# A change to a kernel

A Trainium2 kernel in raw Bass. Each change is traced through the code before it is run; then its result is given, and at the end why.

## The inputs

The reference program's inputs, by name, type and shape:

~~~text
x: float32 [4096, 128]
adj: float32 [4096, 4096]
L0_gnn_W1: float32 [128, 16]
L0_gnn_W2: float32 [16, 128, 128]
L0_gnn_b: float32 [16, 128]
L0_ffn_W_fx: float32 [512, 128]
L0_ffn_b_fx: float32 [512]
L0_ffn_W_x: float32 [512, 128]
L0_ffn_b_x: float32 [512]
L0_ffn_W_slice: float32 [64, 64]
L0_ffn_b_slice: float32 [64]
L0_ffn_temperature: float32 [1, 8, 1, 1]
L0_ffn_hy_in_w: float32 [1168, 512]
L0_ffn_hy_conv_w: float32 [640, 3]
L0_ffn_hy_conv_b: float32 [640]
L0_ffn_hy_dt_bias: float32 [8]
L0_ffn_hy_A_log: float32 [8]
L0_ffn_hy_D: float32 [8]
L0_ffn_hy_fcD_w: float32 [8, 512]
L0_ffn_hy_norm_w: float32 [512]
L0_ffn_hy_out_w: float32 [512, 512]
L0_ffn_out_w: float32 [128, 512]
L0_ffn_out_b: float32 [128]
L1_gnn_x2: float32 [4096, 128]
L1_gnn_eps1: float32 [1]
L1_gnn_eps2: float32 [1]
L1_gnn_W1: float32 [3, 128, 128]
L1_gnn_b1: float32 [3, 128]
L1_gnn_W2: float32 [3, 128, 128]
L1_gnn_b2: float32 [3, 128]
L1_gnn_Wm: float32 [128, 256]
L1_gnn_bm: float32 [128]
L1_ffn_Wr: float32 [128, 8]
L1_ffn_br: float32 [8]
L1_ffn_ln_g: float32 [8, 128]
L1_ffn_ln_b: float32 [8, 128]
L1_ffn_W1: float32 [8, 128, 512]
L1_ffn_b1: float32 [8, 512]
L1_ffn_W2: float32 [8, 512, 128]
L1_ffn_b2: float32 [8, 128]
~~~

## The kernel

This version passes the check below. Parts that the changes do not touch are left out, as marked.

~~~python
import concourse.bass as bass
from concourse import mybir
from contextlib import ExitStack
F32 = mybir.dt.float32
F32R = mybir.dt.float32r
I32 = mybir.dt.int32
ALU = mybir.AluOpType
ACT = mybir.ActivationFunctionType
AX = mybir.AxisListType.X
P = 128
N = 4096
D = 128
BW = 512
NB = N // BW
NT = N // P
TB = BW // P
UJ = 2
NU = NT // UJ
UW = UJ * BW
RING = 4
LEAD = 3
KG = 16
HEADS, HP, G = 8, 64, 64
HG = HEADS * G
HB = HG // P
DI = HEADS * HP
NIN = 2 * DI + 2 * 64 + 2 * HEADS
E = 8
HID = 512
HC = HID // P
STEPS = E * HC
VBANKS = ((3, 4), (1, 7))
PE_TAIL = {0: "layer 0, first", 1: "layer 0, second", 2: "layer 1, first", 3: "layer 1, second", 4: "layer 2, first",
           5: "layer 2, second", 7: "merge", 9: "turn", 19: "turn back", 21: "route", 28: "turn weights"}
ACT_TAIL = {1: "layer 0, first", 2: "layer 0, second", 3: "layer 1, first", 4: "layer 1, second", 5: "layer 2, first",
            6: "layer 2, second", 20: "keep normed", 23: "exponentials", 30: "store weights"}
DVE_TAIL = {8: "merge", 10: "statistics", 12: "root", 14: "second variance", 15: "second root", 17: "norm", 22: "route",
            25: "choose", 29: "keep weights"}
TW = D + 1
EPS = 1e-5
CW = P + 8 * 64 + 64 + P + 64
def build_network(nc, A, out_t, scratch_xn, scratch_w):
    ctx = ExitStack()
    with ctx:
        sems = {}
        def sem(name):
            if name not in sems:
                sems[name] = ctx.enter_context(nc.semaphore(name))
            return sems[name]
        T = {}
        def overlay(nbytes, *groups):
            for group in groups:
                with ExitStack() as st:
                    for name, shape, dt in group:
                        T[name] = st.enter_context(nc.sbuf_tensor("t_" + name, shape, dt))
            ctx.enter_context(nc.sbuf_tensor(f"region_{groups[0][0][0]}", [P, nbytes // 4], F32))
# ... lines 57 to 76 left out
                [("raw", [P, RING, UW], F32), ("ah", [P, RING, UW], F32R), ("al", [P, RING, UW], F32R)],
                [("w2raw", [P, KG * D + KG], F32), ("wx", [P, HB, D], F32), ("wslt", [P, G], F32),
                 ("bxc", [P, HB], F32), ("bxb", [P, HB, P], F32), ("bsl", [P, G], F32),
                 ("tempb", [P, HEADS], F32)],
                [("hin", [P, 4, NIN], F32), ("hout", [P, 4, DI], F32), ("wfxt", [P, DI], F32),
                 ("outwt", [P, 4, D], F32), ("fcdt", [P, 4, HEADS], F32), ("convw", [P, 6, 4], F32),
                 ("normw", [P, 4], F32), ("bfx", [1, DI], F32), ("hvec", [P, 3, HEADS], F32),
                 ("hcst", [P, CW - P], F32), ("slices_t", [P, DI], F32), ("st_t", [P, 4, P], F32)],
                [("gel", [P, 4, BW], F32), ("geh", [P, 4, BW], F32R), ("gelo", [P, 4, BW], F32R),
                 ("xnr", [P, BW], F32), ("wy", [P, 2, BW], F32),
                 ("total", [P, BW], F32)])
        overlay(16384, [("res", [P, N], F32)])
        overlay(12544,
                [("wc", [P, HG], F32), ("cb", [P, HG], F32), ("sums", [P, HB, TW], F32),
                 ("pre", [P, BW], F32)],
                [("g1", [P, BW], F32), ("g2", [P, BW], F32), ("mlp", [P, 8, D], F32), ("unused", [P, 4], F32),
                 ("m1raw", [P, HID], F32), ("m2raw", [P, HID], F32)])
        for name, shape in [("ident", [P, P]), ("stat", [P, TB, 6]), ("mv", [P, TB, 2]), ("ve", [P, TB]),
                            ("lnv", [P, TB]), ("r0", [P, TB]), ("r1", [P, TB]), ("r2", [P, TB]),
                            ("rs", [P, TB]), ("itemp", [P, HEADS]), ("smx", [P, 4, HEADS]),
                            ("sden", [P, 4, HEADS]), ("pause", [P, 1])]:
            T[name] = ctx.enter_context(nc.sbuf_tensor("t_" + name, shape, F32))
        overlay(1792,
                [("outb", [P, 1], F32), ("bmc", [P, 1], F32), ("gbias", [P, 6], F32), ("epsb", [P, 2], F32),
                 ("lngb", [P, 2, E], F32), ("b1c", [P, STEPS], F32), ("wr", [P, E], F32),
                 ("brb", [P, E], F32), ("low", [P, 64], F32), ("b2c", [P, E], F32),
                 ("r3", [P, TB], F32), ("r4", [P, TB], F32), ("r5", [P, TB], F32), ("r6", [P, TB], F32),
                 ("r7", [P, TB], F32), ("r8", [P, TB], F32), ("rt", [P, TB, E], F32), ("rq", [P, TB], F32), ("rkg", [P, TB, E], F32), ("rke", [P, TB, E], F32)])
        (x_n, w2h, w2l, prod, part, acc, x0f, h_n, nmr, hth, htl, node, w1t, gb, wbf, wbh, wbl, sw_t, m1h, m1l, m2h, m2l,
         x0h, x0l, x2raw, hsc, xnh, xnl, mxh, mxl, term_t, lg, xn_n, xn_t, x2h, x2l, wb, raw, ah, al,
         w2raw, wx, wslt, bxc, bxb, bsl, tempb, hin, hout, wfxt, outwt, fcdt, convw, normw, bfx, hvec,
         hcst, slices_t, st_t, gel, geh, gelo, xnr, wy, total, res, wc, cb, sums, pre, g1, g2, mlp, _,
         m1raw, m2raw, ident, stat, mv, ve, lnv, r0, r1, r2, rs, itemp, smx, sden, pause, outb, bmc, gbias, epsb,
         lngb, b1c, wr, brb, low, b2c, r3, r4, r5, r6, r7, r8, rt, rq, rkg, rke) = T.values()
        ps = ctx.enter_context(nc.psum_tensor("ps", [P, 8, 512], F32))
        at = [0]
        def hs(n):
            at[0] += n
            return hsc[:, at[0] - n:at[0]]
        hden, hrden, hrr = hs(4), hs(4), hs(4)
        tn = hs(512).rearrange("p (b d) -> p b d", b=4)
        rrow = hs(512)
        xp = hs(6 * 66).rearrange("p (b t) -> p b t", b=6)
        xc = hs(384).rearrange("p (b t) -> p b t", b=6)
        xe = hs(384).rearrange("p (b t) -> p b t", b=6)
        xtd = hs(512).rearrange("p (b t) -> p b t", b=4)
        bt = hs(128)
# ... lines 124 to 140 left out
        XB, XNB = (g1, m1raw), (g2, m2raw)
# ... lines 142 to 144 left out
        MIXER = ["den", "rden", "norm", "slices_ps", "slices", "st_ps", "st", "in_ps", "pad", "tap0", "tap1", "tap2",
                 "exp", "plus", "recip", "silu", "x_ps", "dt_neg", "dt_exp", "dt_plus", "dt_ln", "dt", "dt_a", "dt_a_min",
                 "keep", "spread", "keep_ps", "scan", "skip", "xdt", "y_ps", "y",
                 "gated_raw", "square", "ms", "ms_ln", "ms_guess", "ms_n1", "ms_n2", "ms_root", "gated", "gated_ps",
                 "ygt", "ot_ps", "ott", "msl_ps", "msl"]
        def mixer_after(eng, step):
            eng.wait_ge(sem("mixer"), MIXER.index(step) + 1)
        def mixer_done(ins):
            ins.then_inc(sem("mixer"), 1)
        block = ctx.enter_context(nc.Block())
        def lo_sem(u):
            return sem("rest_pool") if u % 4 == 3 else sem("rest_dve")
        def lo_val(blk, u):
            return 4 * blk + u // 4 + 1 if u % 4 == 3 else 12 * blk + 3 * (u // 4) + u % 4 + 1
        def before(blk, u, n):
            return (blk, u - n) if u >= n else (None if isinstance(blk, int) and blk == 0 else (blk - 1, u - n + NU))
        def after(blk, u, n):
            return (blk, u + n) if u + n < NU else (blk + 1, u + n - NU)
        def split_act(act, blk, u):
            s = u % RING
            act.wait_ge(sem(f"raw_in{s}"), 16 * (4 * blk + u // 4 + 1))
            prev = before(blk, u, RING)
            if prev:
                act.wait_ge(sem("unit_used"), NU * prev[0] + prev[1] + 1)
            nc.scalar.activation(ah[:, s, :], raw[:, s, :], ACT.Copy).then_inc(sem("rounded"), 1)
        def split_rest(eng, which, blk, u):
            if (u % 4 == 3) != (which is nc.gpsimd):
                return
            s = u % RING
            eng.wait_ge(sem("rounded"), NU * blk + u + 1)
            which.tensor_tensor(al[:, s, :], raw[:, s, :], ah[:, s, :].bitcast(F32), ALU.subtract).then_inc(lo_sem(u), 1)
        def load_unit(sp, blk, ib, u):
            s = u % RING
            prev = before(blk, u, RING)
            if prev:
                sp.wait_ge(lo_sem(prev[1]), lo_val(*prev))
            sp.dma_start(raw[:, s, :], A["adjt"][ib, u]).then_inc(sem(f"raw_in{s}"), 16)
        def mm3(o, wh, wl, mh, ml, start, stop):
            nc.tensor.matmul(o, wh, mh, start=start, stop=False)
            nc.tensor.matmul(o, wh, ml, start=False, stop=False)
            return nc.tensor.matmul(o, wl, mh, start=False, stop=stop)
        def transposes(src, bank, name):
            for q in range(TB):
                last = nc.tensor.transpose(ps[:, bank, q * P:(q + 1) * P], src[:, q * P:(q + 1) * P], ident[:])
            last.then_inc(sem(name), 1)
        def own(ins, tag):
            return ins.then_inc(sem(tag + "_own"), 1)
        def own_step(dve, k, tag, per, n):
            dve.wait_ge(sem(tag + "_own"), per * k + n)
        def ln_stats(dve, k, src, tag, per=5):
            for q in range(TB):
                last = nc.vector.bn_stats(stat[:, q, :], src(q))
            own(last, tag)
            own_step(dve, k, tag, per, 1)
            nc.vector.memset(pause[:], 0.0)
            for q in range(TB):
                last = nc.vector.bn_aggr(mv[:, q, :], stat[:, q, :])
            own(last, tag)
            own_step(dve, k, tag, per, 2)
            nc.vector.tensor_scalar(ve[:], mv[:, :, 1], EPS, None, ALU.add).then_inc(sem(tag + "_ve"), 1)
        def ln_guess(act, k, tag, v, first):
            act.wait_ge(sem(tag + "_ve"), k + 1)
            nc.scalar.activation(lnv[:], v, ACT.Ln).then_inc(sem(tag + "_ln"), 1)
            act.wait_ge(sem(tag + "_ln"), k + 1)
            nc.scalar.activation(first, lnv[:], ACT.Exp, scale=-0.5).then_inc(sem(tag + "_guess"), 1)
        def ln_newton(dve, k, tag, v, first, t1, t2, root, own_tag=None, per=5, n=3):
            o = own_tag or tag
            dve.wait_ge(sem(tag + "_guess"), k + 1)
            own(nc.vector.scalar_tensor_tensor(t1, first, -0.5, first, ALU.mult, ALU.mult), o)
            own_step(dve, k, o, per, n)
            own(nc.vector.tensor_tensor(t2, t1, v, ALU.mult), o)
            own_step(dve, k, o, per, n + 1)
            own(nc.vector.scalar_tensor_tensor(root, t2, 1.5, first, ALU.add, ALU.mult), o)
            own_step(dve, k, o, per, n + 2)
        def ln_apply(src, dst, root, name):
            for q in range(TB):
                last = nc.vector.tensor_scalar(dst(q), src(q), mv[:, q, 0:1], root[:, q:q + 1], ALU.subtract, ALU.mult)
            last.then_inc(sem(name), 1)
        @block.sync
        def _(sp):
            def load(dst, src, name):
                sp.dma_start(dst, src).then_inc(sem(name), 16)
# ... lines 227 to 267 left out
            mixer_after(sp, "msl")
            def second(blk, ib, begin=0):
                for u in range(begin, NU):
                    load_unit(sp, blk, ib, u)
                    if u == 5:
                        if not isinstance(ib, int) or ib > 0:
                            sp.wait_ge(sem("m1_rest"), ib)
                            sp.wait_ge(sem("m2_rest"), ib)
                            sp.wait_ge(sem("b1_used"), ib)
                        load(m1raw[:], A["m1"][ib], "m_in")
                        load(m2raw[:], A["m2"][ib], "m_in")
            for u in range(RING):
                load_unit(sp, NB, 0, u)
            sp.wait_ge(sem("out_ps"), NB)
# ... lines 282 to 287 left out
            def load_block(b):
                if not isinstance(b, int) or b > 0:
                    sp.wait_ge(sem("wb_in"), 16 * b)
                    sp.wait_ge(sem("mx_rest"), b)
                sp.wait_ge(sem("xn_stored"), 16 * (b + 1))
                sp.wait_ge(sem("w_stored"), 16 * (b + 1))
                if not isinstance(b, int) or b > 1:
                    sp.wait_ge(sem("weighted"), E * (b - 1))
                load(xnr[:], scratch_xn[:, bass.ts(b, BW)], "xnr_in")
                load(wb[:, b % 2, :, :], scratch_w[:, bass.ts(b, BW)].partition_broadcast(P), "wb_in")
            def store_block(b):
                sp.wait_ge(sem("added"), (E - 1) * (b + 1))
                sp.dma_start(out_t[:, bass.ts(b, BW)], total[:]).then_inc(sem("out_done"), 16)
            sp.wait_ge(sem("unit_used"), 2 * NU * NB)
            load_block(0)
# ... lines 303 to 310 left out
        def _(pe):
# ... lines 312 to 326 left out
            def h_transposes(b):
                pe.wait_ge(sem("la_xn"), b + 1)
                if not isinstance(b, int) or b > 0:
                    pe.wait_ge(sem("node_ok"), b)
                transposes(h_n[:].rearrange("p a d -> p (a d)"), 0, "h_ps")
# ... lines 332 to 345 left out
                    def vector_pair():
                        if not isinstance(b, int) or b > 0 or q > 1:
                            pe.wait_ge(sem("acc_ok"), TB * b + q - 1)
                        for kc in (0, 1):
                            last = mm3(ps[:, VBANKS[q % 2][kc], :], hh, hl, w2h[:, kc * 512:(kc + 1) * 512],
                                       w2l[:, kc * 512:(kc + 1) * 512], True, True)
                        last.then_inc(sem("hw_dve"), 1)
                    def scalar_pair():
                        for kc in (2, 3):
                            if not isinstance(b, int) or b > 0 or q > 0:
                                pe.wait_ge(sem("prod_half" if kc == 2 else "prod_ok"), TB * b + q)
                            mm3(ps[:, 3 + kc, :], hh, hl, w2h[:, kc * 512:(kc + 1) * 512],
                                w2l[:, kc * 512:(kc + 1) * 512], True, True).then_inc(sem("hw_act"), 1)
# ... lines 359 to 480 left out
            def deslice(b, par):
                if not isinstance(b, int) or b >= 2:
                    pe.wait_ge(sem("x2_ok"), b - 1)
                for hb in range(HB):
                    last = nc.tensor.matmul(ps[:, par, :], msl[:, hb * D:(hb + 1) * D], sw_t[:, hb, bass.ts(b, BW)],
                                            start=(hb == 0), stop=(hb == HB - 1))
                last.then_inc(sem("out_ps"), 1)
            def x2_transposes(b, par, has_next2):
                pe.wait_ge(sem("x2_ok"), b + 1)
                if not isinstance(b, int) or b >= 2:
                    pe.wait_ge(sem("lc_xn"), b - 1)
                for q in range(TB):
                    last = nc.tensor.transpose(ps[:, 2 + par, q * P:(q + 1) * P], XB[par][:, q * P:(q + 1) * P], ident[:])
                last.then_inc(sem("x2n_ps"), 1)
                if has_next2:
                    deslice(b + 2, par)
# ... lines 497 to 505 left out
            def post2(slot, b):
                if 1 <= slot <= 3:
                    layer = slot - 1
                    pe.wait_ge(sem("g_ok"), 2 * (3 * b + layer) + 2)
                    nc.tensor.matmul(ps[:, 4, :], mlp[:, layer, :], g1[:], start=True, stop=True).then_inc(sem("mlp_ps"), 1)
                    nc.tensor.matmul(ps[:, 5, :], mlp[:, 3 + layer, :], g2[:], start=True, stop=True).then_inc(sem("mlp_ps"), 1)
                if slot == 4:
                    pe.wait_ge(sem("g_out"), 2 * b + 2)
                    pe.wait_ge(sem("b1_used"), b + 1)
                    nc.tensor.matmul(ps[:, 6, :], mlp[:, 6, :], g1[:], start=True, stop=False)
                    nc.tensor.matmul(ps[:, 6, :], mlp[:, 7, :], g2[:], start=False, stop=True).then_inc(sem("merge_ps"), 1)
                if slot == 5:
                    pe.wait_ge(sem("x3_ok"), b + 1)
# ... lines 519 to 526 left out
                if slot == 11:
                    pe.wait_ge(sem("x3t_ok"), b + 1)
                    pe.wait_ge(sem("b1_used"), min(b + 2, NB) if isinstance(b, int) else b + 2)
                    for q in range(TB):
                        last = nc.tensor.matmul(ps[:, 6, q * E:(q + 1) * E], g2[:, q * P:(q + 1) * P], wr[:], start=True, stop=True)
# ... lines 532 to 537 left out
            def expert_bias(e):
                pe.wait_ge(sem("m_in"), 32 * (e + 1))
                for hc in range(HC):
                    last = nc.tensor.matmul(ps[:, 6, 64 + hc:65 + hc], m1raw[:, hc * P:(hc + 1) * P],
                                            lngb[:, 1, bass.ts(e, 1)], start=True, stop=True)
                last.then_inc(sem("b1_ps"), 1)
            def pass2(blk, ib, first):
                for u in range(NU):
                    s = u % RING
                    if first:
                        pe.wait_ge(sem("xn_rest"), (UJ * u + UJ - 1) // TB + 1)
                    pe.wait_ge(lo_sem(u), lo_val(blk, u))
                    for j in range(UJ):
                        jt = u * UJ + j
# ... lines 552 to 560 left out
            pe.wait_ge(sem("x2_ok"), NB - 1)
            pe.wait_ge(sem("lc_xn"), NB - 1)
            pass2(NB, 0, True)
            pe.wait_ge(sem("x2_ok"), NB)
# ... lines 565 to 568 left out
            def tail(part):
# ... lines 570 to 578 left out
                if part == "merge":
                    pe.wait_ge(sem("g_out"), 2 * b + 2)
                    nc.tensor.matmul(bank, mlp[:, 6, :], g1[:], start=True, stop=False)
                    nc.tensor.matmul(bank, mlp[:, 7, :], g2[:], start=False, stop=True).then_inc(sem("merge_ps"), 1)
                if part == "turn":
                    pe.wait_ge(sem("x3_ok"), b + 1)
# ... lines 585 to 598 left out
            def up(b, k):
                e, hc = divmod(k, HC)
                if k >= 4 or not isinstance(b, int) or b > 0:
                    pe.wait_ge(sem("gelu_ok"), STEPS * b + k - 3)
                if k == 0:
                    pe.wait_ge(sem("mx_rest"), b + 1)
                cols = bass.ts(b, BW)
                w = slice(hc * P, (hc + 1) * P)
                mm3(ps[:, k % 4, :], m1h[:, e, w], m1l[:, e, w], mxh[:, cols], mxl[:, cols], True, True)\
                    .then_inc(sem("up_ps"), 1)
            def down(b, k):
                e, hc = divmod(k, HC)
                pe.wait_ge(sem("gelu_rest"), STEPS * b + k + 1)
                if hc == 0 and (not isinstance(b, int) or b > 0 or e >= 2):
                    pe.wait_ge(sem("weighted"), E * b + e - 1)
                mm3(ps[:, 4 + e % 2, :], m2h[:, e, hc, :], m2l[:, e, hc, :], geh[:, k % 4, :], gelo[:, k % 4, :],
                    hc == 0, hc == HC - 1).then_inc(sem("down_used"), 1)
            def experts(b, last_block, parts={}):
                for k in range(STEPS):
                    if k + 3 < STEPS:
                        up(b, k + 3)
                    elif not last_block:
                        up(b + 1, k + 3 - STEPS)
                    if k in parts:
                        tail(parts[k])
                    down(b, k)
            pe.wait_ge(sem("m1_rest"), E)
            pe.wait_ge(sem("m2_rest"), E)
            pe.wait_ge(sem("b1_used"), E)
            pe.wait_ge(sem("wt_ok"), NB - 1)
            pe.wait_ge(sem("g_ok"), 6 * (NB - 1) + 2)
            for k in range(3):
                up(0, k)
# ... lines 632 to 636 left out
        def _(act):
# ... lines 638 to 647 left out
            def h_norm(b):
                act.wait_ge(sem("la_shift"), b + 1)
                if not isinstance(b, int) or b > 0:
                    act.wait_ge(sem("h_ps"), b)
                for q in range(TB):
                    last = nc.scalar.activation(h_n[:, q, :], x_n[:, TB * b + q, :], ACT.Identity, bias=nmr[:, q:q + 1],
                                                scale=rs[:, q:q + 1])
                last.then_inc(sem("la_xn"), 1)
            def h_round(b, par):
                act.wait_ge(sem("h_ps"), b + 1)
                nc.scalar.activation(hth[:, par, :], ps[:, 0, :], ACT.Copy).then_inc(sem("ht_round"), 1)
            def x0_round(t, s):
                act.wait_ge(sem("x0_full"), t + 1)
                nc.scalar.activation(x0h[:, t, :], x0f[:, s, :], ACT.Copy).then_inc(sem("x0_round"), 1)
            def basis(b, par, has_next, has_next2):
                act.wait_ge(sem("node_ps"), b + 1)
                nc.scalar.activation(node[:, par].rearrange("p q k -> p (q k)"), ps[:, 0, 0:TB * KG], ACT.Copy)\
                    .then_inc(sem("node_ok"), 1)
                act.wait_ge(sem("node_ok"), b + 1)
                for q in range(TB):
# ... lines 668 to 670 left out
                    for i in range(8):
# ... lines 672 to 676 left out
                        if i % 4 == 3:
                            last.then_inc(sem("prod_ok" if i == 7 else "prod_half"), 1)
                    if not isinstance(b, int) or b > 0 or q >= 2:
                        x0_round(TB * b + q - 2, (q - 2) % TB)
# ... lines 681 to 702 left out
            def post1(slot, b):
                if slot == 1:
                    act.wait_ge(sem("x1_ok"), b + 1)
                    nc.scalar.activation(res[:, bass.ts(b, BW)], xn_t[:], ACT.Copy).then_inc(sem("res1_ok"), 1)
                if slot == 1:
                    ln_guess(act, b, "lb", ve[:], r0[:])
# ... lines 709 to 721 left out
            def pass1(ib, first, last):
                for u in range(NU):
                    nxt = after(ib, u, LEAD)
                    if u + LEAD < NU or not last:
                        split_act(act, *nxt)
                    if not first:
                        post1(u, ib - 1)
# ... lines 729 to 777 left out
            def post2(slot, b):
                if slot == 0:
                    act.wait_ge(sem("unit_used"), NU * NB + NU * (b + 1))
                    if not isinstance(b, int) or b > 0:
                        act.wait_ge(sem("xn_stored"), 16 * b)
                        act.wait_ge(sem("w_stored"), 16 * b)
                    nc.scalar.activation(g1[:], ps[:, 2 + b % 2, :], ACT.Copy, scale=epsb[:, 0:1]).then_inc(sem("g_ok"), 1)
                    nc.scalar.activation(g2[:], ps[:, b % 2, :], ACT.Copy, scale=epsb[:, 1:2]).then_inc(sem("g_ok"), 1)
                if 1 <= slot <= 3:
                    i = slot - 1
                    name = "g_out" if i == 2 else "g_ok"
                    act.wait_ge(sem("mlp_ps"), 6 * b + 2 * i + 1)
                    nc.scalar.activation(g1[:], ps[:, 4, :], ACT.Relu, bias=gbias[:, i:i + 1]).then_inc(sem(name), 1)
                    act.wait_ge(sem("mlp_ps"), 6 * b + 2 * i + 2)
                    nc.scalar.activation(g2[:], ps[:, 5, :], ACT.Relu, bias=gbias[:, 3 + i:4 + i]).then_inc(sem(name), 1)
                if slot == 6:
                    ln_guess(act, b, "ld", ve[:], r0[:])
                if slot == 7:
                    ln_guess(act, b, "le", r4[:], r5[:])
                if slot == 10:
                    act.wait_ge(sem("x3t_ps"), b + 1)
                    act.wait_ge(sem("res3_ok"), b + 1)
                    nc.scalar.activation(g2[:], ps[:, 7, :], ACT.Copy).then_inc(sem("x3t_ok"), 1)
                    act.wait_ge(sem("x3t_ok"), b + 1)
                    act.dma_start(scratch_xn[:, bass.ts(b, BW)], g2[:]).then_inc(sem("xn_stored"), 16)
                if slot == 12:
                    act.wait_ge(sem("router_sub"), b + 1)
                    nc.scalar.activation(rt[:], rt[:], ACT.Exp).then_inc(sem("router_exp"), 1)
                if slot == 15:
                    act.wait_ge(sem("wt_ok"), b + 1)
                    act.dma_start(scratch_w[:, bass.ts(b, BW)], g1[0:E, :]).then_inc(sem("w_stored"), 16)
            def pass2(blk, ib, first, last):
                for u in range(NU):
                    nxt = after(blk, u, LEAD)
                    if u + LEAD < NU or not last:
                        split_act(act, *nxt)
                    if not first:
                        post2(u, ib - 1)
                    if u == 8:
                        act.wait_ge(sem("m_in"), 32 * (ib + 1))
                        nc.scalar.activation(m2h[:, ib, :, :], m2raw[:].rearrange("p (c d) -> p c d", c=HC), ACT.Copy)\
                            .then_inc(sem("m2_round"), 1)
            act.wait_ge(sem("out_ps"), NB)
# ... lines 821 to 828 left out
            def tail(part):
                b, bank = NB - 1, ps[:, 7, :]
                if part.startswith("layer"):
                    i, second = int(part[6]), part.endswith("second")
                    act.wait_ge(sem("mlp_ps"), 6 * b + 2 * i + 1 + second)
                    nc.scalar.activation((g2 if second else g1)[:], bank, ACT.Relu, bias=gbias[:, 3 * second + i:3 * second + i + 1])\
                        .then_inc(sem("g_out" if i == 2 else "g_ok"), 1)
                if part == "keep normed":
                    post2(10, b)
                if part == "exponentials":
                    post2(12, b)
                if part == "store weights":
                    post2(15, b)
            def mx_round(b):
                act.wait_ge(sem("xnr_in"), 16 * (b + 1))
                nc.scalar.activation(mxh[:, bass.ts(b, BW)], xnr[:], ACT.Copy).then_inc(sem("mx_round"), 1)
            def gelu(b, k):
                act.wait_ge(sem("up_ps"), STEPS * b + k + 1)
                if k >= 4 or not isinstance(b, int) or b > 0:
                    act.wait_ge(sem("gelu_rest"), STEPS * b + k - 3)
                nc.scalar.activation(gel[:, k % 4, :], ps[:, k % 4, :], ACT.Gelu, bias=b1c[:, k:k + 1]).then_inc(sem("gelu_ok"), 1)
            def gelu_round(k):
                act.wait_ge(sem("gelu_ok"), k + 1)
                if k >= 4:
                    act.wait_ge(sem("down_used"), k - 3)
                nc.scalar.activation(geh[:, k % 4, :], gel[:, k % 4, :], ACT.Copy).then_inc(sem("gelu_round_act"), 1)
            def experts(b, last_block, parts={}):
                for k in range(STEPS):
                    if k + 2 < STEPS:
                        gelu(b, k + 2)
                        if parts and k % 2 == 1:
                            gelu_round(k + 2)
                    elif not last_block:
                        gelu(b + 1, k + 2 - STEPS)
                    if k in parts:
                        tail(parts[k])
                    if k == 16 and not last_block:
                        mx_round(b + 1)
            act.wait_ge(sem("unit_used"), 2 * NU * NB)
            act.wait_ge(sem("b1_used"), E)
            mx_round(0)
            gelu(0, 0)
# ... lines 871 to 877 left out
        def _(dve):
            nc.vector.memset(sums[:], 0.0).then_inc(sem("sums_ok0"), 1)
            nc.vector.memset(xn_n[:, :, D:TW], 1.0).then_inc(sem("ones_ok"), 1)
            def la_norm(b, part):
                if part == 0:
                    ln_stats(dve, b, lambda q: x_n[:, b * TB + q, :], "la")
                else:
                    ln_newton(dve, b, "la", ve[:], r0[:], r1[:], r2[:], rs[:])
                    nc.vector.scalar_tensor_tensor(nmr[:], mv[:, :, 0], -1.0, rs[:], ALU.mult, ALU.mult).then_inc(sem("la_shift"), 1)
# ... lines 887 to 889 left out
            nc.vector.tensor_copy(bxb[:], bxc[:].unsqueeze(2).to_broadcast([P, HB, P])).then_inc(sem("bias_cols"), 1)
            nc.vector.tensor_scalar(itemp[:], tempb[:], 1e-6, None, ALU.max).then_inc(sem("temp_max"), 1)
            dve.wait_ge(sem("temp_max"), 1)
            nc.vector.reciprocal(itemp[:], itemp[:]).then_inc(sem("itemp"), 1)
            dve.wait_ge(sem("itemp"), 1)
            la_norm(0, 1)
            def heads(ap):
                return ap.rearrange("p (h g) -> p h g", h=HEADS)
# ... lines 898 to 900 left out
                    def every2(ap):
                        return ap.rearrange("p (i r g) -> p i r g", r=2, g=G)[:, :, r, :]
                    def bank(pair):
                        return ps[:, pair[r], 0:4 * G].rearrange("p (i g) -> p i g", g=G)
# ... lines 905 to 915 left out
            nc.vector.tensor_tensor(wbl[:], wbf[:], wbh[:].bitcast(F32), ALU.subtract).then_inc(sem("wb_rest"), 1)
            def h_rest(b, par):
                dve.wait_ge(sem("ht_round"), b + 1)
                nc.vector.tensor_tensor(htl[:, par, :], ps[:, 0, :], hth[:, par, :].bitcast(F32), ALU.subtract)\
                    .then_inc(sem("ht_rest"), 1)
            def x0_full(t, s):
                dve.wait_ge(sem("acc_sum"), t + 1)
                dve.wait_ge(sem("tree3"), t + 1)
                if not isinstance(t, int) or t > 3:
                    dve.wait_ge(sem("x0_rest"), t - 3)
                nc.vector.tensor_tensor(x0f[:, s, :], acc[:, s % 2, 0, :], part[:, s % 2, 0, :], ALU.add).then_inc(sem("x0_full"), 1)
            def x0_rest(t, s):
                dve.wait_ge(sem("x0_round"), t + 1)
                nc.vector.tensor_tensor(x0l[:, t, :], x0f[:, s, :], x0h[:, t, :].bitcast(F32), ALU.subtract).then_inc(sem("x0_rest"), 1)
            def basis(b, par, has_next, has_next2):
                if has_next:
                    la_norm(b + 1, 1)
                dve.wait_ge(sem("node_ok"), b + 1)
                for q in range(TB):
                    t = TB * b + q
                    if not isinstance(b, int) or b > 0 or q > 1:
                        dve.wait_ge(sem("x0_full"), t - 1)
                    dve.wait_ge(sem("hw_dve"), t + 1)
                    for i in range(4):
                        for c in range(2):
                            k, src, a = 4 * c + i, ps[:, VBANKS[q % 2][c], i * D:(i + 1) * D], acc[:, q % 2, c, :]
                            if i == 0:
                                ins = nc.vector.tensor_scalar(a, src, node[:, par, q, k:k + 1], None, ALU.mult)
                            else:
                                dve.wait_ge(sem(f"chain{c}"), 3 * t + i)
                                ins = nc.vector.scalar_tensor_tensor(a, src, node[:, par, q, k:k + 1], a, ALU.mult, ALU.add)
                            if i < 3:
                                ins.then_inc(sem(f"chain{c}"), 1)
                    ins.then_inc(sem("acc_ok"), 1)
                    if q == 2 and has_next:
                        h_rest(b + 1, 1 - par)
                    if not isinstance(b, int) or b > 0 or q > 2:
                        x0_rest(t - 3, (q - 3) % TB)
                    if not isinstance(b, int) or b > 0 or q > 0:
                        x0_full(t - 1, (q - 1) % TB)
                    if q == 1 and has_next2:
                        la_norm(b + 2, 0)
            h_rest(0, 0)
            fold()
            dve.wait_ge(sem("x_in"), 16)
            la_norm(1, 0)
            basis(0, 0, True, True)
            with dve.Fori(0, NB // 2 - 2) as i:
                basis(2 * i + 1, 1, True, True)
                basis(2 * i + 2, 0, True, True)
            basis(NB - 3, 1, True, True)
# ... lines 967 to 973 left out
            def hg(ap):
                return ap.rearrange("p (h g) -> p h g", h=HEADS)
            def post1(slot, b):
                if slot == 0:
                    dve.wait_ge(sem("unit_used"), NU * (b + 1))
                    nc.vector.tensor_tensor(pre[:], ps[:, b % 2, :], term_t[:, bass.ts(b, BW)], ALU.add).then_inc(sem("pre_ok"), 1)
                    dve.wait_ge(sem("pre_ok"), b + 1)
                    nc.vector.scalar_tensor_tensor(xn_t[:], pre[:], 0.0, res[:, bass.ts(b, BW)], ALU.max, ALU.add)\
# ... lines 982 to 988 left out
                if 5 <= slot < 9:
                    q = slot - 5
                    dve.wait_ge(sem("lg_ps"), TB * b + q + 1)
                    nc.vector.tensor_tensor(lg[:, q, :], ps[:, 3 + q % 2, :], cb[:], ALU.add).then_inc(sem("lg_ok"), 1)
                    dve.wait_ge(sem("lg_ok"), TB * b + q + 1)
                    nc.vector.tensor_reduce(smx[:, q, :], hg(lg[:, q, :]), AX, ALU.max).then_inc(sem("lg_max"), 1)
# ... lines 995 to 1006 left out
            def pass1(ib, first, last):
                for u in range(NU):
                    nxt = after(ib, u, LEAD)
                    if u in (0, 2) and not first:
                        post1(u, ib - 1)
                    if u + LEAD < NU or not last:
                        split_rest(dve, nc.vector, *nxt)
                    if u not in (0, 2) and not first:
                        post1(u, ib - 1)
# ... lines 1016 to 1032 left out
            dve.wait_ge(sem("mixer_in"), 16 * 13)
            nc.vector.tensor_scalar(hvec[:, 1, :], hvec[:, 1, :], 88.0, None, ALU.min).then_inc(sem("alog_min"), 1)
            mixer_after(dve, "slices_ps")
            nc.vector.tensor_copy(slices_t[:], ps[:, 2, :])
# ... lines 1037 to 1068 left out
            dve.wait_ge(sem("gate_exp"), 1)
            nc.vector.tensor_scalar(ze[0:64, :], ze[0:64, :], 1.0, None, ALU.add).then_inc(sem("gate_own"), 1)
            dve.wait_ge(sem("gate_own"), 1)
            nc.vector.reciprocal(zs[0:64, :], ze[0:64, :]).then_inc(sem("gate_own"), 1)
# ... lines 1073 to 1127 left out
            def x2_block(b, par):
                dve.wait_ge(sem("out_ps"), b + 1)
                if not isinstance(b, int) or b >= 2:
                    dve.wait_ge(sem("x2n_ps"), b - 1)
                    dve.wait_ge(sem("res2_ok"), b - 1)
                nc.vector.scalar_tensor_tensor(XB[par][:], ps[:, par, :], outb[:], res[:, bass.ts(b, BW)], ALU.add, ALU.add)\
                    .then_inc(sem("x2_ok"), 1)
            def xn_rest(b, par):
                dve.wait_ge(sem("xn_round"), b + 1)
                nc.vector.tensor_tensor(xnl[:, bass.ts(b, TB), :], XNB[par][:].rearrange("p (t d) -> p t d", t=TB),
                                        xnh[:, bass.ts(b, TB), :].bitcast(F32), ALU.subtract).then_inc(sem("xn_rest"), 1)
            def x2_norm(b, par, has_next):
                if has_next:
                    x2_block(b + 1, 1 - par)
                dve.wait_ge(sem("x2n_ps"), b + 1)
                ln_stats(dve, b, lambda q: ps[:, 2 + par, q * P:(q + 1) * P], "lc")
                if not isinstance(b, int) or b > 0:
                    xn_rest(b - 1, 1 - par)
                ln_newton(dve, b, "lc", ve[:], r0[:], r1[:], r2[:], rs[:])
                nc.vector.scalar_tensor_tensor(r3[:], mv[:, :, 0], -1.0, rs[:], ALU.mult, ALU.mult).then_inc(sem("lc_shift"), 1)
# ... lines 1148 to 1159 left out
            def e4(ap):
                return ap.rearrange("p q e -> p (q e)")
            def post2(slot, b, router_bank=6):
# ... lines 1163 to 1169 left out
                if slot == 7:
# ... lines 1171 to 1174 left out
                    own_step(dve, b, "ld", 12, 7)
                    nc.vector.tensor_scalar(r4[:], r3[:], EPS, None, ALU.add).then_inc(sem("le_ve"), 1)
                if slot == 8:
                    ln_newton(dve, b, "le", r4[:], r5[:], r6[:], r7[:], r8[:], "ld", 12, 8)
# ... lines 1179 to 1220 left out
                if slot == 15:
                    dve.wait_ge(sem("wt_ps"), b + 1)
                    nc.vector.tensor_copy(g1[0:E, :], ps[0:E, 7, :]).then_inc(sem("wt_ok"), 1)
            def expert_weights(e):
                dve.wait_ge(sem("m_in"), 32 * (e + 1))
                g = lngb[:, 0, bass.ts(e, 1)]
                nc.vector.tensor_scalar(m1h[:, e, :], m1raw[:], g, None, ALU.mult).then_inc(sem("m1_round"), 1)
                dve.wait_ge(sem("m1_round"), e + 1)
                nc.vector.scalar_tensor_tensor(m1l[:, e, :], m1raw[:], g, m1h[:, e, :].bitcast(F32), ALU.mult, ALU.subtract)\
# ... lines 1230 to 1234 left out
                nc.vector.tensor_tensor(b1c[:, bass.ts(e, HC)], ps[:, 6, 64:64 + HC], b1c[:, bass.ts(e, HC)], ALU.add)\
                    .then_inc(sem("b1_used"), 1)
            def pass2(blk, ib, first, last):
                for u in range(NU):
                    nxt = after(blk, u, LEAD)
                    early = u in (5, 7, 8)
                    if early and not first:
                        post2(u, ib - 1)
                    if u + LEAD < NU or not last:
                        split_rest(dve, nc.vector, *nxt)
                    if not early and not first:
                        post2(u, ib - 1)
                    if u == 10:
                        expert_weights(ib)
# ... lines 1249 to 1254 left out
            def step(ins, count):
                ins.then_inc(sem("tail_own"), 1)
                dve.wait_ge(sem("tail_own"), count)
            def root_newton(v, out, t1, t2, count):
                step(nc.vector.tensor_scalar(out.bitcast(I32), v.bitcast(I32), 1, None, ALU.logical_shift_right), count + 1)
                step(nc.vector.tensor_scalar(out.bitcast(I32), out.bitcast(I32), -1, 0x5f3759df, ALU.mult, ALU.add), count + 2)
                for i in range(3):
                    c = count + 3 + 3 * i
                    step(nc.vector.scalar_tensor_tensor(t1, out, -0.5, out, ALU.mult, ALU.mult), c)
                    step(nc.vector.tensor_tensor(t2, t1, v, ALU.mult), c + 1)
                    step(nc.vector.scalar_tensor_tensor(out, t2, 1.5, out, ALU.add, ALU.mult), c + 2)
            def tail(part):
                b, bank = NB - 1, ps[:, 7, :]
                if part == "merge":
                    dve.wait_ge(sem("merge_ps"), b + 1)
                    nc.vector.scalar_tensor_tensor(g2[:], bank, bmc[:], res[:, b * BW:N], ALU.add, ALU.add).then_inc(sem("x3_ok"), 1)
                if part == "statistics":
                    dve.wait_ge(sem("x3n_ps"), b + 1)
# ... lines 1273 to 1292 left out
            def split(b, k):
                dve.wait_ge(sem("gelu_ok"), STEPS * b + k + 1)
                if k >= 4 or not isinstance(b, int) or b > 0:
                    dve.wait_ge(sem("down_used"), STEPS * b + k - 3)
                if isinstance(b, int) and b == 0 and k % 2 == 1:
                    dve.wait_ge(sem("gelu_round_act"), k // 2 + 1)
                else:
                    nc.vector.tensor_copy(geh[:, k % 4, :], gel[:, k % 4, :]).then_inc(sem("gelu_round"), 1)
                    dve.wait_ge(sem("gelu_round"), STEPS * b + k + 1 - STEPS // 2 if not (isinstance(b, int) and b == 0) else k // 2 + 1)
                nc.vector.tensor_tensor(gelo[:, k % 4, :], gel[:, k % 4, :], geh[:, k % 4, :].bitcast(F32), ALU.subtract)\
                    .then_inc(sem("gelu_rest"), 1)
# ... lines 1304 to 1307 left out
                if e >= 2:
                    dve.wait_ge(sem("added"), (E - 1) * b + max(1, e - 2))
                elif not isinstance(b, int) or b > 0:
                    dve.wait_ge(sem("added"), (E - 1) * b)
                ins = nc.vector.scalar_tensor_tensor(wy[:, e % 2, :], ps[:, 4 + e % 2, :], b2c[:, e:e + 1], wb[:, b % 2, e, :],
                                                     ALU.add, ALU.mult)
                if e == 0:
                    ins.then_inc(sem("first_own"), 1)
                    dve.wait_ge(sem("first_own"), b + 1)
                    ins = nc.vector.tensor_tensor(wy[:, 0, :], res[:, bass.ts(b, BW)], wy[:, 0, :], ALU.add)
                ins.then_inc(sem("weighted"), 1)
            def mx_rest(b):
                dve.wait_ge(sem("mx_round"), b + 1)
                nc.vector.tensor_tensor(mxl[:, bass.ts(b, BW)], xnr[:], mxh[:, bass.ts(b, BW)].bitcast(F32), ALU.subtract)\
                    .then_inc(sem("mx_rest"), 1)
            def experts(b, last_block, parts={}):
                for k in range(STEPS):
                    if k + 2 < STEPS:
                        split(b, k + 2)
                    elif not last_block:
                        split(b + 1, k + 2 - STEPS)
                    if k in parts:
                        tail(parts[k])
                    if k % HC == HC - 1:
                        weigh(b, k // HC)
                    if k == 17 and not last_block:
                        mx_rest(b + 1)
            dve.wait_ge(sem("res3_ok"), NB - 1)
            mx_rest(0)
            split(0, 0)
            split(0, 1)
# ... lines 1339 to 1344 left out
        def _(pool):
# ... lines 1346 to 1361 left out
            def post1(slot, b):
                if 6 <= slot < 10:
                    q = slot - 6
                    pool.wait_ge(sem("lg_max"), TB * b + q + 1)
                    nc.gpsimd.tensor_tensor(hg(lg[:, q, :]), hg(lg[:, q, :]), smx[:, q, :].unsqueeze(2).to_broadcast([P, HEADS, G]),
                                            ALU.subtract).then_inc(sem("lg_sub"), 1)
                if 9 <= slot < 13:
                    q = slot - 9
                    pool.wait_ge(sem("lg_rec"), TB * b + q + 1)
                    nc.gpsimd.tensor_tensor(hg(lg[:, q, :]), hg(lg[:, q, :]), sden[:, q, :].unsqueeze(2).to_broadcast([P, HEADS, G]),
                                            ALU.mult).then_inc(sem("sw_ok"), 1)
            def hg(ap):
                return ap.rearrange("p (h g) -> p h g", h=HEADS)
            def pass1(ib, first, last):
                for u in range(NU):
                    nxt = after(ib, u, LEAD)
                    if u + LEAD < NU or not last:
                        split_rest(pool, nc.gpsimd, *nxt)
                    if not first:
                        post1(u, ib - 1)
# ... lines 1382 to 1389 left out
            def keep(b, par):
                pool.wait_ge(sem("x2_ok"), b + 1)
                nc.gpsimd.tensor_copy(res[:, bass.ts(b, BW)], XB[par][:]).then_inc(sem("res2_ok"), 1)
            with pool.Fori(0, NB // 2) as i:
                keep(2 * i, 0)
                keep(2 * i + 1, 1)
            def post2(slot, b):
                if slot == 6:
                    pool.wait_ge(sem("x3_ok"), b + 1)
                    nc.gpsimd.tensor_copy(res[:, bass.ts(b, BW)], g2[:]).then_inc(sem("res3_ok"), 1)
            def pass2(blk, ib, first, last):
                for u in range(NU):
                    nxt = after(blk, u, LEAD)
                    if u + LEAD < NU or not last:
                        split_rest(pool, nc.gpsimd, *nxt)
                    if not first:
                        post2(u, ib - 1)
# ... lines 1407 to 1410 left out
            def add(b):
                for e in range(1, E):
                    if isinstance(b, int) and b == 0 and e == 2:
                        post2(6, NB - 1)
                    pool.wait_ge(sem("weighted"), E * b + e + 1)
                    if e > 1:
                        pool.wait_ge(sem("added"), (E - 1) * b + e - 1)
                    elif not isinstance(b, int) or b > 0:
                        pool.wait_ge(sem("out_done"), 16 * b)
                    nc.gpsimd.tensor_tensor(total[:], wy[:, 0, :] if e == 1 else total[:], wy[:, e % 2, :], ALU.add)\
                        .then_inc(sem("added"), 1)
# ... lines 1422 to 1424 left out
def kernel(**inputs):
# ... lines 1426 to 1442 left out
    low = np.tile(np.tril(np.ones((E, E), np.float32), -1).reshape(1, 64), (P, 1))
    cst = np.concatenate([np.eye(P, dtype=np.float32), np.tile(own, (1, HEADS)), first_off, side, low], 1)
# ... lines 1445 to 1467 left out
    ins = {k: nc.dram_tensor("in_" + k, a.shape, F32, kind="ExternalInput").ap() for k, a in arrays.items()}
    out_t = nc.dram_tensor("out_t", (D, N), F32, kind="ExternalOutput").ap()
    scratch_xn = nc.dram_tensor("scratch_xn", (D, N), F32).ap()
    scratch_w = nc.dram_tensor("scratch_w", (E, N), F32).ap()
# ... lines 1472 to 1475 left out
~~~

## The check

Each version is built for the chip and then run in the instruction-level simulator with its race detector on. The run must end, and the outputs must be finite and agree with the reference within bounds. A version can fail by a data race, a semaphore race, a deadlock, NaN or inf, wrong values, a read of memory that it has not written, or a refusal by the build. The simulator fills memory that was never written with NaN and refuses most reads of bytes that still belong to an earlier tile. The race detector takes semaphore waits and drains, with what follows from them, as order. Queue order serves between TensorE's matmuls and transposes, except in the row-tile case below; on another engine it does not order a compute instruction's write after an earlier compute instruction's read, whatever the distance. It also counts as data races, when nothing orders them, two engines on one PSUM bank and 32-partition quadrant, reads included; two matmuls from different row tiles of one tiling mode into one bank and quadrant; and two Pool instructions in which different Q7 cores both read or both write the same 16 partitions, the cores being counted from each operand's start partition. A wait on an engine's compute instruction covers its earlier compute instructions. Most reads of SBUF or PSUM bytes last written under another tensor's name are refused, padding included.

## Change 1, to the kernel above

~~~diff
--- before.py
+++ after.py
@@ -89,7 +89,7 @@
         overlay(12544,
                 [("wc", [P, HG], F32), ("cb", [P, HG], F32), ("sums", [P, HB, TW], F32),
                  ("pre", [P, BW], F32)],
-                [("g1", [P, BW], F32), ("g2", [P, BW], F32), ("mlp", [P, 8, D], F32), ("unused", [P, 4], F32),
+                [("g1", [P, BW], F32), ("g2", [P, BW], F32), ("mlp", [P, 8, D], F32), ("gap", [P, 4], F32),
                  ("m1raw", [P, HID], F32), ("m2raw", [P, HID], F32)])
         for name, shape in [("ident", [P, P]), ("stat", [P, TB, 6]), ("mv", [P, TB, 2]), ("ve", [P, TB]),
                             ("lnv", [P, TB]), ("r0", [P, TB]), ("r1", [P, TB]), ("r2", [P, TB]),
@@ -157,7 +157,11 @@
         def lo_val(blk, u):
             return 4 * blk + u // 4 + 1 if u % 4 == 3 else 12 * blk + 3 * (u // 4) + u % 4 + 1
         def before(blk, u, n):
-            return (blk, u - n) if u >= n else (None if isinstance(blk, int) and blk == 0 else (blk - 1, u - n + NU))
+            if u >= n:
+                return blk, u - n
+            if isinstance(blk, int) and blk == 0:
+                return None
+            return blk - 1, u - n + NU
         def after(blk, u, n):
             return (blk, u + n) if u + n < NU else (blk + 1, u + n - NU)
         def split_act(act, blk, u):
@@ -613,7 +617,7 @@
                     pe.wait_ge(sem("weighted"), E * b + e - 1)
                 mm3(ps[:, 4 + e % 2, :], m2h[:, e, hc, :], m2l[:, e, hc, :], geh[:, k % 4, :], gelo[:, k % 4, :],
                     hc == 0, hc == HC - 1).then_inc(sem("down_used"), 1)
-            def experts(b, last_block, parts={}):
+            def experts(b, last_block, parts=()):
                 for k in range(STEPS):
                     if k + 3 < STEPS:
                         up(b, k + 3)
@@ -852,7 +856,7 @@
                 if k >= 4:
                     act.wait_ge(sem("down_used"), k - 3)
                 nc.scalar.activation(geh[:, k % 4, :], gel[:, k % 4, :], ACT.Copy).then_inc(sem("gelu_round_act"), 1)
-            def experts(b, last_block, parts={}):
+            def experts(b, last_block, parts=()):
                 for k in range(STEPS):
                     if k + 2 < STEPS:
                         gelu(b, k + 2)
@@ -933,6 +937,8 @@
                 dve.wait_ge(sem("node_ok"), b + 1)
                 for q in range(TB):
                     t = TB * b + q
+                    if q == 2 and has_next:
+                        h_rest(b + 1, 1 - par)
                     if not isinstance(b, int) or b > 0 or q > 1:
                         dve.wait_ge(sem("x0_full"), t - 1)
                     dve.wait_ge(sem("hw_dve"), t + 1)
@@ -947,8 +953,6 @@
                             if i < 3:
                                 ins.then_inc(sem(f"chain{c}"), 1)
                     ins.then_inc(sem("acc_ok"), 1)
-                    if q == 2 and has_next:
-                        h_rest(b + 1, 1 - par)
                     if not isinstance(b, int) or b > 0 or q > 2:
                         x0_rest(t - 3, (q - 3) % TB)
                     if not isinstance(b, int) or b > 0 or q > 0:
@@ -1320,7 +1324,7 @@
                 dve.wait_ge(sem("mx_round"), b + 1)
                 nc.vector.tensor_tensor(mxl[:, bass.ts(b, BW)], xnr[:], mxh[:, bass.ts(b, BW)].bitcast(F32), ALU.subtract)\
                     .then_inc(sem("mx_rest"), 1)
-            def experts(b, last_block, parts={}):
+            def experts(b, last_block, parts=()):
                 for k in range(STEPS):
                     if k + 2 < STEPS:
                         split(b, k + 2)
~~~

### Trace

1. Hunks in order.
 - Overlay list: the 16-byte-per-partition tensor `"unused"` becomes `"gap"`, with the same shape, place and order.
 - `before`: the conditional expression becomes three returns. It feeds `unit_used` and `lo_sem` wait values.
 - PE `experts`: the default `parts={}` becomes `parts=()`.
 - ACT `experts`: the same.
 - DVE `basis`, two hunks: `h_rest(b + 1, 1 - par)` moves from after the q == 2 accumulation to before its first wait. It touches PSUM bank 0, `hth`/`htl` slot 1 - par, `ht_round` and `ht_rest`.
 - DVE `experts`: the same default change.

2. Rename. Names go into `T` in declaration order, and `T.values()` is unpacked with `_` between `mlp` and `m1raw`. Could `"gap"` replace another key and shorten the unpacking? The tuple lists every other key by its variable name, and none is `gap`. The count and positions stay, nobody writes or reads `_`, and the size is still [P, 4] F32. The overlay's region name comes from `groups[0][0][0]`, which is `wc` and unchanged.

3. `before`. Values with n = RING = 4:
 - (0, 2, 4): u < n and integer block 0, so None in both forms.
 - (0, 7, 4): (0, 3) in both.
 - (3, 1, 4): (2, 1 - 4 + 16) = (2, 13) in both.
 - A loop-register block with u = 0: `isinstance` is false, giving (blk - 1, 12) in both.
 The callers test `if prev:`, and a tuple of two is true. The emitted waits are the same.

4. Defaults. The uses are `k in parts`, `parts[k]` under that test, and ACT's `if parts and k % 2 == 1`. An empty tuple is false and contains nothing, so no branch flips. Calls that pass a dictionary are not affected.

5. The move, DVE order in block b with t = 4b + q.
 - Before: the q = 2 chain gives `acc_ok` = 4b+3, then `h_rest(b+1)`, `x0_rest(4b-1)`, `x0_full(4b+1)`.
 - After: the q = 1 work (`acc_ok` = 4b+2, `x0_rest`, `x0_full(4b)`, `la_norm(b+2, 0)` if present), then `h_rest(b+1)` waiting `ht_round >= b+2`, then the q = 2 chain.
 The only DVE results now withheld until `ht_round` arrives are the chain signals of tile 4b+2 and `acc_ok` = 4b+3. The `x0_full` count 4b+2 was behind `h_rest` already.

6. Does `ht_round` = b+2 need `acc_ok` = 4b+3, which would be a cycle? `h_round(b+1)` waits `h_ps >= b+2`. `h_transposes(b+1)` waits `la_xn >= b+2` and `node_ok >= b+1`. `h_norm(b+1)` waits `la_shift >= b+2`, which comes from `la_norm(b+1, 1)` at the head of DVE's basis(b), and `h_ps >= b+1`. None of these names `acc_ok`.

7. Could an earlier queue entry on PE need it? `vector_pair` waits `acc_ok >= TB*b + q - 1`: q = 2 needs 4b+1 and q = 3 needs 4b+2, both signalled before the moved call. Only q = 0 of block b+1 asks for 4(b+1) - 1 = 4b+3. That block's pairs use the split of h for b+1, which itself comes after `ht_rest`. First trip, b = 0: q = 2 needs 1 and q = 3 needs 2; DVE has given 2. Middle, b = 3: q = 3 needs 14, and DVE has given 14 after q = 1. Last with `has_next`, b = 6: q = 3 needs 26, given.

8. Could an earlier ACT entry need it? In q = 2, ACT runs `x0_round(4b)`, which needs `x0_full >= 4b+1`, incremented at the end of DVE's q = 1. That `x0_full(4b)` waits `acc_sum` and `tree3` >= 4b+1, so it concerns tile 4b. If `h_round` stood behind `x0_round(4b+1)`, which needs count 4b+2, the old order would have hung too, because `h_rest` preceded that signal. The place of `h_round` and the waits of the products and `tree` are left out. `prod_half`/`prod_ok` feed the scalar pairs, and the printed `scalar_pair` at q = 3 needs only `prod_ok` of q = 2. No printed line ties these to DVE's q = 2 sum, so the suspicion of a cycle stays unsupported, with a small remainder in the hidden lines.

9. Data behind `h_rest(b+1)`. It reads bank 0 and `hth[1-par]`. `ht_round >= b+2` proves ACT's copy of the same transposes complete, and that copy waited `h_ps`. PE's write and ACT's read of bank 0 are therefore over. The Trainium skill's PSUM page warns that two engines on one bank and quadrant collide even when both only read; this wait separates the two reads. The products and sums of DVE use banks 1, 7, 3, 4, and the scalar pairs use 5, 6, so an earlier h_rest meets none of those banks.

10. The write of `htl[1-par]`: PE read that slot in block b-1. `h_rest` now stands behind `hw_dve >= 4b+2` rather than 4b+3. Either value comes from a PE matmul of block b, after all of block b-1's matmuls. The slot is free, also for b = 0, where slot 1 has its first write.

11. What did `ht_rest` carry as order for others? It used to cover DVE's q = 2 chain and now covers only up to q = 1. A consumer could have used it for the acc or node reads of tile 4b+2. Banks 3/4 (q even) are next overwritten at q = 0 of b+1, with the explicit `acc_ok >= 4b+3`. `node[1-par]` is rewritten for b+1, and its previous DVE readers are block b-1's chains, which still precede h_rest. `node[par]` is rewritten for b+2, whose `ht_rest` follows all of block b. `rs`/`nmr` are rewritten by `la_norm(b+2, 1)` after h_rest's `ht_round` wait, as before.

12. Neighbours on DVE. The q = 2 chain writes `acc[0]`, and its `x0_full >= 4b+1` wait remains after h_rest. Later scalar operations keep their `chain{c}` waits, 3t + i. The following `x0_full` reads `acc` of tile t-1 under `acc_sum >= t`. The pause of h_rest supplied no order to either. Increment counts per block do not change, so no semaphore value shifts. In the final block `has_next` makes the call vanish in both places.

13. Weighing. Five hunks are neutral. The riskiest new access is the early read of bank 0 with the `htl` write. `dve.wait_ge(sem("ht_round"), b + 1)` inside `h_rest` closes it, and PE's `acc_ok` bound of 4b+2 at q = 3 leaves no cycle on the printed lines. The forecast is a pass, with a deadlock through the left-out `tree` or ACT placement as the remaining risk.

Verdict before the run: it passes the check (chance of passing: 92 in 100).

### Result

The version passed the check.

## Why change 1 passed

A near version failed with a data race:

~~~text
RaceCondition: Single-core race (core 0)
WRITE(t_m1raw) without proper synchronization with prior op READ(t_pre) which is PE instruction #1791, but this WRITE is only synchronized with PE instructions through #1783.
Prior Instruction I-1454 :  PE Matmult out=[dt.float32@ps_set:[[4096, 128], [1, 512]]] in=[dt.float32@t_sw_t_set+13312:[[16384, 128], [1, 512]], dt.float32@t_pre_set+384:[[512, 128], [1, 128]]] start_tensor_calc=False stop_tensor_calc=True tile_size=(128, 128) tile_position=(0, 0)  update:S[out_ps]++1
[cut]
~~~

From that version to this one:

~~~diff
--- before.py
+++ after.py
@@ -90,5 +90,5 @@
                 [("wc", [P, HG], F32), ("cb", [P, HG], F32), ("sums", [P, HB, TW], F32),
                  ("pre", [P, BW], F32)],
-                [("g1", [P, BW], F32), ("g2", [P, BW], F32), ("mlp", [P, 8, D], F32),
+                [("g1", [P, BW], F32), ("g2", [P, BW], F32), ("mlp", [P, 8, D], F32), ("gap", [P, 4], F32),
                  ("m1raw", [P, HID], F32), ("m2raw", [P, HID], F32)])
         for name, shape in [("ident", [P, P]), ("stat", [P, TB, 6]), ("mv", [P, TB, 2]), ("ve", [P, TB]),
@@ -106,5 +106,5 @@
          x0h, x0l, x2raw, hsc, xnh, xnl, mxh, mxl, term_t, lg, xn_n, xn_t, x2h, x2l, wb, raw, ah, al,
          w2raw, wx, wslt, bxc, bxb, bsl, tempb, hin, hout, wfxt, outwt, fcdt, convw, normw, bfx, hvec,
-         hcst, slices_t, st_t, gel, geh, gelo, xnr, wy, total, res, wc, cb, sums, pre, g1, g2, mlp,
+         hcst, slices_t, st_t, gel, geh, gelo, xnr, wy, total, res, wc, cb, sums, pre, g1, g2, mlp, _,
          m1raw, m2raw, ident, stat, mv, ve, lnv, r0, r1, r2, rs, itemp, smx, sden, pause, outb, bmc, gbias, epsb,
          lngb, b1c, wr, brb, low, b2c, r3, r4, r5, r6, r7, r8, rt, rq, rkg, rke) = T.values()
~~~

The likeliest break is the earlier `h_rest(b + 1, 1 - par)`. Its `ht_round >= b + 2` wait puts the bank 0 read after the ScalarE read. The printed PE waits need at most `acc_ok` 4b+2 before the next block, so they form no cycle. The ScalarE placement is left out.

The near version shows what the 16-byte `("gap", [P, 4], F32)` does. By sizes alone, `pre` starts at 2048 + 2048 + 2064 = 6160 and ends at 8208. Without the gap `m1raw` starts at 2048 + 2048 + 4096 = 8192, over the last bytes of `pre`. With it `m1raw` starts where `pre` ends.

The message's matmul reads `t_pre_set+384`, 128 columns, and `t_sw_t_set+13312` = 3·4096 + 2·512: hb 3 of `deslice(2, 0)`, whose `msl` is evidently held in `pre`. The write is likely `x2_block(1, 1)` into `XB[1]`. It waits only for `out_ps` 2; four transposes and four matmuls after that give #1783 + 8 = #1791. The deciding rule is the check's: a write and another engine's access to the same bytes race when nothing orders them. Byte addresses and waits come from the code.

The trace in hindsight. The forecast was right. Steps 5 to 9 decided it: the withheld signals, the `acc_ok` bounds and the `ht_round` wait recount correctly. Step 8 is incomplete in "needs only `prod_ok` of q = 2": `scalar_pair` waits for `prod_half` with kc 2 and `prod_ok` with kc 3, both at least 4b+3 when q is 3. ScalarE signals the `prod_half` of a tile before its `prod_ok`, so the latest signal needed is still `prod_ok` of q = 2 and the conclusion stands. Steps 8 and 10 lean on left-out ScalarE, `tree` and PE order; the pass settles the doubt about a deadlock under the check, and a chip run was not run. Step 2 kept size and place but did not add up the bytes that the tensor holds apart.

To carry over. When a seemingly unused tensor in an overlay is renamed, moved or dropped, add up the byte offsets of both groups and check whether it keeps a later write off bytes that another engine still reads.
